# A change to a kernel

A Trainium2 kernel in raw Bass. Each change is traced through the code before it is run; then its result is given, and at the end why.

## The inputs

From the reference program:

~~~python
kernel_name = 'mk_audio_tower_d1_tok_audfeat2048_r4_e97e9c'
~~~

The reference program's inputs, by name, type and shape:

~~~text
x: float32 [128, 375, 512]
L0_attn_Wq: float32 [512, 512]
L0_attn_Wk: float32 [128, 512]
L0_attn_Wv: float32 [128, 512]
L0_attn_Wo: float32 [512, 512]
L0_ffn_gate_w: float32 [512, 8]
L0_ffn_w1: float32 [8, 512, 448]
L0_ffn_w2: float32 [8, 448, 512]
L0_ffn_w3: float32 [8, 512, 448]
L0_ffn_sw1: float32 [512, 448]
L0_ffn_sw2: float32 [448, 512]
L0_ffn_sw3: float32 [512, 448]
L0_ffn_expert_bias: float32 [8]
~~~

## The kernel

This version passes the check below. Parts that the changes do not touch are left out, as marked.

~~~python
from contextlib import ExitStack
import concourse.bass as bass
from concourse import mybir
F32 = mybir.dt.float32
F32R = mybir.dt.float32r
BF16 = mybir.dt.bfloat16
I32 = mybir.dt.int32
U32 = mybir.dt.uint32
ALU = mybir.AluOpType
ACT = mybir.ActivationFunctionType
AX = mybir.AxisListType
P = 128
PASSES = ((0, 0), (0, 1), (1, 0))
EPS = 1e-5
GROUP_TILES = 3
GROUP = GROUP_TILES * P
class Signal:
    def __init__(self, sem, per=1, batches=None):
        self.sem, self.per, self.batches = sem, per, batches
    def at(self, batch, k=None):
        j, off = batch
        if self.batches and isinstance(j, int) and 2 * j + off >= self.batches:
            j, off, k = 0, self.batches - 1, None
        value = 2 * self.per * j + (self.per * off + (self.per if k is None else k))
        return max(value, 0) if isinstance(value, int) else value
# ... lines 26 to 28 left out
    def of(self, batch):
        return self.sems[batch[1] % 2]
    def at(self, batch):
        value = 16 * self.per * batch[0] + 16 * self.per * (batch[1] // 2 + 1)
        return max(value, 0) if isinstance(value, int) else value
def back(batch, k):
    return (batch[0], batch[1] - k)
def audio_tower(nc, x, wq, wk, wv, wo, gate_w, w1, w2, w3, sw1, sw2, sw3, expert_bias, cos, sin, out):
    NB, C3, D = x.shape
    C = C3 // 3
    E, _, HID = w1.shape
    HD = 64
    NH = wq.shape[0] // HD
    NKV = wk.shape[0] // HD
    G = NH // NKV
    QKV = (NH + 2 * NKV) * HD
    QK = (NH + NKV) * HD
    KC = D // P
    HC = 4
# ... lines 48 to 51 left out
    ENTRY = 2
    NOWHERE = 1 << 22
    TILES = (2 * TOKENS - E) // P + E
    TRIPLES, PAIRS = (TILES - E) // 3, E
# ... lines 56 to 59 left out
    LAG = 3
    VW = HD + 1
    assert NB % 2 == 0 and D == 512 and HW * HC == HID and NH == 8 and NKV == 2
    REGIONS = -(-(E * CAP + GROUP) // P) * P
    routed = nc.dram_tensor("routed_entries", (REGIONS, ENTRY), F32).ap()
    normed = nc.dram_tensor("normed_rows", (TOKENS, D), F32).ap()
    with ExitStack() as ctx:
        def sem(name):
            return ctx.enter_context(nc.semaphore(name))
        def sbuf(name, shape, dt=F32, where=ctx):
            return where.enter_context(nc.sbuf_tensor(name, shape, dt))
# ... lines 71 to 74 left out
        ps = ctx.enter_context(nc.psum_tensor("ps", [P, 8, 512], F32))
        ident = sbuf("ident", [P, P])
        base = sbuf("base", [P, E])
        T = GROUP_TILES
        early = sbuf("early", [P, 2 * KC * HID])
        weights_raw = sbuf("weights_raw", [P, KC, D])
        entries = [sbuf(f"entries{p}", [P, T, ENTRY]) for p in range(2)]
        rows = [sbuf(f"rows{i}", [P, D]) for i in range(T)]
# ... lines 83 to 87 left out
        first_row = sbuf("first_row", [1, E])
        tiles_f = sbuf("tiles_f", [1, E])
        whole = sbuf("whole", [1, E])
        whole_i = sbuf("whole_i", [1, E], I32)
        spare = sbuf("spare", [1, 1])
        spare_i = sbuf("spare_i", [1, 1], I32)
        sums = [sbuf(f"sums{q}", [1, 2, 2 * E]) for q in range(2)]
        kinds = sbuf("kinds", [1, 2, E + 1])
        skip = sbuf("skip", [1, 2, E])
        THIRD = 16
        ONE_THIRD = float((1 << THIRD) // 3 + 1)
        assert TILES * ((1 << THIRD) // 3 + 1) < 1 << 24
        assert 2 * 3 * D + D == 2 * KC * HID
        raws = (early[:, 0:KC * HID].rearrange("p (k h) -> p k h", k=KC),
# ... lines 102 to 115 stand in the diff
        w2s = resident("w2s", [P, HC, D])
        TAIL = HID - 3 * P
        assert 2 * TAIL == P and HC == 4
        cos_t = sbuf("cos_t", [P, HD], F32, tower)
        sin_t = sbuf("sin_t", [P, HD], F32, tower)
        bias_t = sbuf("bias_t", [P, E], F32, tower)
        iota8 = sbuf("iota8", [P, E], F32, tower)
        tri = sbuf("tri", [P, P], BF16, tower)
        ones16 = sbuf("ones16", [P, P], BF16, tower)
        mhalf = sbuf("mhalf", [P, 1], F32, tower)
        tokf = sbuf("tokf", [P, 1], F32, tower)
        X = [early[:, p * 3 * D:(p + 1) * 3 * D].rearrange("p (a d) -> p a d", a=3) for p in range(2)]
        xn = early[:, 6 * D:7 * D]
# ... lines 129 to 135 stand in the diff
        x_scaled, qk_hi, qk_lo = signal("x_scaled"), signal("qk_hi"), signal("qk_lo")
        blanked = sem("blanked")
        QS = 1.0 / float(C) ** 0.25
        with ExitStack() as c0:
            EVEN = C // 16 * 16
            q_in, kv_in, o_in, w1_in, w3_in, w2_in, small_in, rest_in = (
                c0.enter_context(nc.semaphore(n)) for n in
                ("q_in", "kv_in", "o_in", "w1_in", "w3_in", "w2_in", "small_in", "rest_in"))
            s_const, s_const2, s_pe, s_hi, s_lo, s_set, s_empty = (
                c0.enter_context(nc.semaphore(n)) for n in
# ... lines 146 to 291 left out
        h2 = pair("h2", [P, D])
        y = pair("y", [P, D])
        yT = parts("yT", [P, KC, P])
        th = one("th", [P, HID])
        ga = one("ga", [P, HID])
        gb = one("gb", [P, HID])
        hT = parts("hT", [P, HC, P])
        h3 = pair("h3", [P, D])
        nl, ex, se, rse = one("nl", [P, 1]), one("ex", [P, E]), one("se", [P, 1]), one("rse", [P, 1])
        sc, met, v8, i8 = one("sc", [P, E]), one("met", [P, E]), one("v8", [P, E]), one("i8", [P, E], U32)
        i2 = one("i2", [P, 2])
        oh = one("oh", [P, 2, E])
        m16 = one("m16", [P, E], BF16)
        junk = one("junk", [P, E])
        posb = one("posb", [P, E])
        slotf = one("slotf", [P, 2])
        slot = pair("slot", [P, 2], I32)
        entry = [pair(f"entry{k}_", [P, ENTRY]) for k in range(2)]
        h3_out, y_out = (dma_signal(n) for n in ("h3_out", "y_out"))
        scattered = dma_signal("scattered", 2)
        wo_ps, xT_ps, vT_ps, eT_ps = signal("wo_ps"), signal("xT_ps"), signal("vT_ps"), signal("eT_ps", KC)
        q_ps, yT_ps, kv_ps = signal("q_ps"), signal("yT_ps"), signal("kv_ps")
        up_ps, qk_ps, rT_ps, hT_ps = signal("up_ps", 2), signal("qk_ps", KC), signal("rT_ps"), signal("hT_ps")
        s_ps, o_ps, pv_ps, aT_ps = signal("s_ps", 2), signal("o_ps"), signal("pv_ps", 2), signal("aT_ps")
        rank_ps, dn_ps = signal("rank_ps"), signal("dn_ps")
        xT_hi, vT_hi, yT_hi, v_sb, th_sb = (signal(n) for n in ("xT_hi", "vT_hi", "yT_hi", "v_sb", "th_sb"))
        ex_sb, e_sb, qkT_hi, hT_hi = signal("ex_sb"), signal("e_sb", KC), signal("qkT_hi"), signal("hT_hi")
# ... lines 319 to 324 left out
        rope_sb, nl_sb, ga_sb, gb_sb = signal("rope_sb", 3), signal("nl_sb"), signal("ga_sb"), signal("gb_sb")
        qkT_lo, hT_lo, pick, m16_sb = signal("qkT_lo"), signal("hT_lo"), signal("pick", 12), signal("m16_sb")
        rden_sb, attn_sb, rz_sb = signal("rden_sb", 2), signal("attn_sb", 2), signal("rz_sb")
        e_lo = signal("e_lo", KC)
        h3_sb, aT_lo, place = signal("h3_sb"), signal("aT_lo"), signal("place", 5)
# ... lines 330 to 332 left out
        def alone(eng):
            eng.sem_inc(past, 1)
# ... lines 335 to 352 left out
        RANKS = D - 2 * E
        CAPF = 50.0
        TANH = 1.0 / (16.0 * CAPF)
        with nc.Block() as block:
            @block.sync
            def _(sp):
# ... lines 359 to 361 left out
                def load(b):
# ... lines 363 to 366 left out
                    src = x[n] if isinstance(n, int) else x[bass.ds(n, 1)].rearrange("o c d -> (o c) d")
                    sp.dma_start(X[b[1] % 2][0:C, :, :],
                                 src.rearrange("(a c) d -> c a d", a=3)).then_inc(x_in.of(b), 16)
                def first_weights():
# ... lines 371 to 377 left out
                    for side in range(2):
                        sp.dma_start(raws[2][side * TAIL:(side + 1) * TAIL, 3, :],
                                     w2[0, 3 * P:HID, :]).then_inc(w_in[2].of((0, 0)), 16)
                def step(t, has, n):
                    f, g = back(t, 2), back(t, 3)
                    if n == NB:
                        first_weights()
                    if has(-1):
                        load(back(t, -1))
                    if has(2):
# ... lines 388 to 403 stand in the diff
            def _(pe):
                def turn(bank, src):
                    for k in range(KC):
                        last = nc.tensor.transpose(ps[:, bank, k * C:(k + 1) * C], src[0:C, k * P:(k + 1) * P],
                                                   ident[0:C, 0:C])
                    return last
                def step(t, has, n):
# ... lines 411 to 415 left out
                    def scores(i):
# ... lines 417 to 425 left out
                        for n_, (b, c) in enumerate(PASSES):
                            last = nc.tensor.matmul(ps[:, (i + 1) % 2, :], qk[b][0:C, 0, i * P:(i + 1) * P],
                                                    qk[c][0:C, 1, :], start=(n_ == 0), stop=(n_ == 2))
                        last.then_inc(qk_ps.sem, 1)
                    def turn_weights(j):
# ... lines 431 to 434 left out
                        for i in range(KC):
                            last = nc.tensor.transpose(ps[:, j % 2, i * P:(i + 1) * P], e[:, i, j * P:(j + 1) * P],
                                                       ident[:])
                        last.then_inc(eT_ps.sem, 1)
# ... lines 439 to 441 left out
                    def attend(kv):
                        pe.wait_ge(p_sb.sem, p_sb.at(f, kv + 1))
                        for j in range(G):
                            last = nc.tensor.matmul(ps[0:C, 7 - kv, j * VW:(j + 1) * VW],
# ... lines 446 to 451 stand in the diff
                    if has(3):
                        pe.wait_ge(tanh_sb.sem, tanh_sb.at(f))
                        product(pe, ps[0:C, 7, 0:HID], yT, w3s, P, 0, HID, yT_lo.sem, yT_lo.at(g)).then_inc(up_ps.sem, 1)
# ... lines 455 to 457 left out
                    if has(0):
                        pe.wait_ge(x_in.of(t), x_in.at(t))
                        pe.wait_ge(qkT_lo.sem, qkT_lo.at(f))
                        for k in range(KC):
                            last = nc.tensor.transpose(ps[:, 2, k * C:(k + 1) * C],
                                                       X[p][0:C, 2, k * P:(k + 1) * P], ident[0:C, 0:C])
                        last.then_inc(vT_ps.sem, 1)
                    if has(1):
                        pe.wait_ge(xn_sb.sem, xn_sb.at(a))
                        pe.wait_ge(place.sem, place.at(back(g, 1)))
                        turn(3, xn).then_inc(xT_ps.sem, 1)
                    if has(2):
                        pe.wait_ge(v_sb.sem, v_sb.at(f))
                        pe.wait_ge(gb_sb.sem, gb_sb.at(g))
                        attend(0)
                        pe.wait_ge(ga_sb.sem, ga_sb.at(g))
                        attend(1)
                    if has(1):
# ... lines 476 to 481 stand in the diff
                        for k in range(3):
                            nc.tensor.transpose(ps[:, 2, k * C:(k + 1) * C], gb[0:C, k * P:(k + 1) * P],
                                                ident[0:C, 0:C])
                        nc.tensor.transpose(ps[0:TAIL, 2, 3 * C:4 * C], gb[0:C, 3 * P:HID],
                                            ident[0:C, 0:C]).then_inc(hT_ps.sem, 1)
# ... lines 487 to 502 left out
                    if has(3):
                        pe.wait_ge(attn_sb.sem, attn_sb.at(f))
                        pe.wait_ge(hT_hi.sem, hT_hi.at(g))
                        for part in range(2):
                            for k in range(3):
                                down_part(k, part)
                        pe.wait_ge(hT_lo.sem, hT_lo.at(g))
                        for part in range(2):
                            down_part(3, part)
# ... lines 512 to 523 stand in the diff
                        pe.wait_ge(hT_lo.sem, hT_lo.at(g))
                        if has(0):
                            pe.wait_ge(vT_sb.sem, vT_sb.at(t))
                        for k in range(NH // 2 + 1):
                            last = nc.tensor.transpose(ps[:, 2 + k // 4, (k % 4) * C:(k % 4 + 1) * C],
                                                       rc[0:C, k * P:(k + 1) * P], ident[0:C, 0:C])
                        last.then_inc(rT_ps.sem, 1)
# ... lines 531 to 541 left out
                    if has(1):
# ... lines 543 to 546 left out
                        for kv in range(NKV):
                            r = slice(kv * HD, (kv + 1) * HD)
                            for i, (b, c) in enumerate(PASSES):
                                last = nc.tensor.matmul(ps[0:C, 5 + 2 * kv, 0:G * C], qkT[b][r, NH // 2, :],
# ... lines 551 to 564 left out
            def _(act):
# ... lines 566 to 576 left out
                def step(t, has, n):
# ... lines 578 to 614 left out
                    if has(0):
# ... lines 616 to 621 left out
                        for i in range(KC):
                            nc.scalar.activation(e[:, i, :], e[:, i, :], ACT.Copy,
                                                 scale=rz[:, i:i + 1]).then_inc(e_norm.sem, 1)
# ... lines 625 to 640 left out
                    if has(0):
# ... lines 642 to 645 left out
                        nc.scalar.activation(vT[0][:, :, :], vT_full[:, :, :], ACT.Copy).then_inc(vT_hi.sem, 1)
# ... lines 647 to 651 left out
                    if has(1):
                        act.wait_ge(rT_ps.sem, rT_ps.at(a))
                        act.wait_ge(s_ps.sem, s_ps.at(f))
                        nc.scalar.activation(qkT[0][:, 0:4, :], ps[:, 2, 0:4 * C].rearrange("p (k c) -> p k c", k=4),
# ... lines 656 to 661 stand in the diff
                    if has(1):
                        soften(0)
                    if has(0):
                        act.wait_ge(o_ps.sem, o_ps.at(t))
                        act.wait_ge(h2_sb.sem, h2_sb.at(f))
                        nc.scalar.activation(h[p][0:C, :], ps[0:C, 0, :], ACT.Copy).then_inc(h_sb.sem, 1)
# ... lines 668 to 682 stand in the diff
                            nc.vector.tensor_reduce(negmax[:, i:i + 1], ps[:, (i + 1) % 2, :], AX.X, ALU.max,
                                                    negate=True).then_inc(max_sb.sem, 1)
                    def weights_lo(j):
                        dve.wait_ge(e_hi.sem, e_hi.at(t, j + 1))
                        dve.wait_ge(o_ps.sem, o_ps.at(a))
                        nc.vector.tensor_tensor(e_cut[1][:, j, :], ps[:, j % 2, :], e_cut[0][:, j, :].bitcast(F32),
                                                ALU.subtract).then_inc(e_lo.sem, 1)
                    def normalise(kv):
# ... lines 691 to 693 left out
                        nc.vector.reciprocal(rd_v, av[:, :, HD]).then_inc(rden_sb.sem, 1)
                        dve.wait_ge(rden_sb.sem, rden_sb.at(f, kv + 1))
                        dve.wait_ge(aT_ps.sem, aT_ps.at(g))
                        nc.vector.tensor_tensor(attn[0:C, kv * G:(kv + 1) * G, :], av[:, :, 0:HD],
                                                rd_v[:, :, None].to_broadcast([C, G, HD]),
                                                ALU.mult).then_inc(attn_sb.sem, 1)
                    def chosen(ins):
                        ins.then_inc(pick.sem, 1)
                        c[0] += 1
                        dve.wait_ge(pick.sem, pick.at(g, c[0]))
# ... lines 704 to 709 stand in the diff
                        dve.wait_ge(st1_sb.sem, st1_sb.at(a))
                        alone(dve)
                        nc.vector.bn_aggr(ag1[0:C, :], st1[0:C, :]).then_inc(ag1_sb.sem, 1)
                    if has(3):
                        dve.wait_ge(th_sb.sem, th_sb.at(g))
# ... lines 715 to 719 left out
                    if has(1):
                        dve.wait_ge(rs1_sb.sem, rs1_sb.at(a))
# ... lines 722 to 745 stand in the diff
                    if has(0):
                        dve.wait_ge(e_sb.sem, e_sb.at(t))
                        dve.wait_ge(e_norm.sem, e_norm.at(a))
                        nc.vector.reciprocal(rz[:, :], total[:, :]).then_inc(rz_sb.sem, 1)
# ... lines 750 to 776 stand in the diff
                    if has(1):
                        dve.wait_ge(rT_ps.sem, rT_ps.at(f))
# ... lines 779 to 782 left out
                        nc.vector.tensor_tensor(rc[0:C, :].rearrange("p (h d) -> p h d", h=heads),
                                                flat.rearrange("p (h d) -> p h d", h=heads),
                                                cos_t[0:C, None, :].to_broadcast([C, heads, HD]),
                                                ALU.mult).then_inc(rope_sb.sem, 1)
# ... lines 787 to 805 left out
                    if has(2):
                        dve.wait_ge(rs2_sb.sem, rs2_sb.at(f))
                        dve.wait_ge(y_out.of(back(f, 2)), y_out.at(back(f, 2)))
                        nc.vector.tensor_scalar(y[pf][0:C, :], h2[pf][0:C, :], ag2[0:C, 0:1], rs2[0:C, :],
                                                ALU.subtract, ALU.mult).then_inc(y_sb.sem, 1)
                    if has(1):
                        dve.wait_ge(qkT_hi.sem, qkT_hi.at(a))
                        nc.vector.tensor_tensor(qkT[1][:, 0:4, :], ps[:, 2, 0:4 * C].rearrange("p (k c) -> p k c", k=4),
# ... lines 814 to 877 stand in the diff
                then(nc.vector.tensor_copy(sums[0][:, :, E:2 * E], kinds[:, :, 0:E]))
                upto = running(2)
                then(nc.vector.tensor_scalar(skip[:, 0, :], triples, -float(GROUP), float(CAP), ALU.mult, ALU.add))
                then(nc.vector.tensor_tensor(skip[:, 1, :], kinds[:, 0, 1:E + 1], triples, ALU.subtract))
                then(nc.vector.tensor_scalar(skip[:, 1, :], skip[:, 1, :], float(GROUP), float(CAP), ALU.mult, ALU.add))
# ... lines 883 to 903 left out
            def _(pool):
# ... lines 905 to 922 left out
                def step(t, has, n):
# ... lines 924 to 926 left out
                    if has(0):
# ... lines 928 to 930 left out
                        nc.gpsimd.tensor_tensor(out=vT[1][:, :, 0:C], in0=vT_full[:, :, :],
                                                in1=vT[0][:, :, 0:C].bitcast(F32),
                                                op=ALU.subtract).then_inc(vT_lo.sem, 1)
                    if has(1):
                        pool.wait_ge(rope_sb.sem, rope_sb.at(a))
                        pool.wait_ge(rT_ps.sem, rT_ps.at(f))
                        alone(pool)
                        nc.gpsimd.tensor_tensor(out=rc[0:C, :], in0=rc[0:C, :], in1=rsn[0:C, :],
# ... lines 939 to 944 stand in the diff
                            alone(pool)
                        cut_scores(back(t, -1))
                    if has(3):
                        if n == LAG:
                            pool.wait_ge(blanked, 16)
                        pool.wait_ge(pick.sem, pick.at(g))
                        pool.wait_ge(place.sem, place.at(g))
# ... lines 952 to 959 left out
                for i in range(T):
                    nc.gpsimd.indirect_dma_start(
                        rows[i][:], None, normed, bass.IndirectOffsetOnAxis(
                            ap=entries[0][:, i, 0:1].bitcast(I32), axis=0),
                        bounds_check=pool.to_reg(TOKENS - 1), oob_is_err=False).then_inc(rows_in[i], 16)
        tower.close()
        with ExitStack() as c2:
            def pair(name, shape, dt=F32):
                return [sbuf(f"{name}{p}", shape, dt, c2) for p in range(2)]
            FULL = 3
            BLOCKS = FULL + 1
            assert 2 * TAIL == P and T == 3
# ... lines 972 to 978 stand in the diff
            th, ga, vb = (sbuf(n, [P, GROUP], F32, c2) for n in ("eth", "ega", "evb"))
            gb = pair("egb", [P, GROUP])
            uT = [sbuf("uT_hi", [P, BLOCKS, GROUP], F32R, c2), sbuf("uT_lo", [P, FULL, GROUP], F32R, c2)]
            res = [sbuf(f"res{i}", [P, D], F32, c2) for i in range(T)]
            def tiles(name, per=1):
# ... lines 984 to 993 stand in the diff
                return 2 if isinstance(j, int) and off >= TRIPLES else T
            def tile_of(group, i):
# ... lines 996 to 1020 left out
            with nc.Block() as block:
                @block.sync
                def _(sp):
                    def at(table, group):
                        n = 2 * group[0] + group[1]
                        return table[0:1, n:n + 1] if isinstance(n, int) else table[0:1, bass.ds(n, 1)]
# ... lines 1027 to 1136 left out
                def _(act):
                    def split_up(group, n):
                        act.wait_ge(w_in[n].of(group), w_in[n].at(group))
                        act.wait_ge(u_ps.sem, u_ps.at(block_of(back(group, 2), FULL)))
                        nc.scalar.activation(W13[group[1] % 2][0][:, :, n * HID:(n + 1) * HID], raws[n][:],
                                             ACT.Copy).then_inc(w_hi[n].sem, 1)
# ... lines 1143 to 1146 left out
                    def scale_rows(group, i):
                        act.wait_ge(rows_in[i], landed(group))
                        nc.scalar.activation(rows[i][:], rows[i][:], ACT.Copy,
                                             scale=entries[group[1] % 2][:, i, 1:2]).then_inc(scaled.sem, 1)
# ... lines 1151 to 1154 left out
                    def tanh(group, c, n=P):
# ... lines 1156 to 1159 left out
                        nc.scalar.activation(th[0:n, 0:m], ps[0:n, 2 + 2 * (c % 2), 0:m], ACT.Tanh,
                                             scale=0.5).then_inc(th_sb.sem, 1)
# ... lines 1162 to 1165 left out
                    def small_end(group, after, left):
                        tanh(group, 3, TAIL)
                        act.wait_ge(gb_sb.sem, gb_sb.at(back(block_of(group, FULL), BLOCKS)))
                        nc.scalar.activation(vb[0:TAIL, 0:P * size(group)], ps[TAIL:P, 4, 0:P * size(group)], ACT.Copy).then_inc(vb_sb.sem, 1)
# ... lines 1170 to 1172 left out
                        if left:
                            rows_hi(after, 1)
                            split_down(after)
                            if size(after) > 2:
                                rows_hi(after, 2)
# ... lines 1178 to 1187 stand in the diff
                        if size(group) == 2:
                            tanh(group, 0)
                            if left:
                                split_up(after, 0)
# ... lines 1192 to 1220 left out
                def _(dve):
# ... lines 1222 to 1229 left out
                    def split_up(group, n):
                        part = slice(n * HID, (n + 1) * HID)
                        w = W13[group[1] % 2]
                        dve.wait_ge(w_hi[n].sem, w_hi[n].at(group))
                        nc.vector.tensor_tensor(w[1][:, :, part], raws[n][:], w[0][:, :, part].bitcast(F32),
                                                ALU.subtract).then_inc(w_lo[n].sem, 1)
# ... lines 1236 to 1267 left out
                    def inner_lo(group, c):
# ... lines 1269 to 1274 left out
                        else:
                            nc.vector.tensor_tensor(uT[0][TAIL:P, c, 0:m], gb[c % 2][0:TAIL, 0:m],
                                                    uT[0][0:TAIL, c, 0:m].bitcast(F32),
                                                    ALU.subtract).then_inc(uT_lo.sem, 1)
# ... lines 1279 to 1281 left out
                        dve.wait_ge(added.sem, added.at(earlier(group, i)))
                        nc.vector.tensor_copy(res[i][:], ps[:, RES_BANK[i], :]).then_inc(res_sb.sem, 1)
                    def work(group, first, left):
# ... lines 1285 to 1292 stand in the diff
                            split_down(group)
                        for c in range(FULL):
                            gate(group, c)
                            if left and c < 2 and size(group) == 2:
# ... lines 1297 to 1385 left out
~~~

## The check

Each version is built for the chip and then run in the instruction-level simulator with its race detector on. The run must end, and the outputs must be finite and agree with the reference within bounds. A version can fail by a data race, a semaphore race, a deadlock, NaN or inf, wrong values, a read of memory that it has not written, or a refusal by the build. The simulator fills memory that was never written with NaN and refuses most reads of bytes that still belong to an earlier tile.

## Change 1, to the kernel above

~~~diff
--- before.py
+++ after.py
@@ -102,14 +102,22 @@
                 early[:, KC * HID:2 * KC * HID].rearrange("p (k h) -> p k h", k=KC), weights_raw[:, :, :])
         def pair_of(name, per=1):
             return DmaSignal(*(sem(f"{name}_{p}") for p in range(2)), per)
+        mixed = sbuf("mixed", [P, 2 * KC * 2 * HID], F32R)
+        assert 2 * KC * QKV + 2 * KC * P == 2 * KC * 2 * HID
+        first_up = [mixed[:, q * KC * 2 * HID:(q + 1) * KC * 2 * HID].rearrange("p (k h) -> p k h", k=KC) for q in range(2)]
         entries_in = pair_of("entries_in")
         rows_in = [sem(f"rows_in_{i}") for i in range(T)]
         w_in = [pair_of("w_in0"), pair_of("w_in1", 2), pair_of("w_in2", 3)]
         tables = sem("tables")
+        scaled = Signal(sem("t_scaled"))
+        w_hi, w_lo = ([Signal(sem(f"{part}{n}")) for n in range(3)] for part in ("w_hi", "w_lo"))
         tower = ctx.enter_context(ExitStack())
         def resident(name, shape):
             return (sbuf(name + "_hi", shape, F32R, tower), sbuf(name + "_lo", shape, F32R, tower))
-        wqkv = resident("wqkv", [P, KC, QKV])
+        wqkv = [mixed[:, q * KC * QKV:(q + 1) * KC * QKV].rearrange("p (k h) -> p k h", k=KC) for q in range(2)]
+        TAIL_OF_WQKV = 2 * KC * QKV
+        vT = [mixed[:, TAIL_OF_WQKV + q * KC * P:TAIL_OF_WQKV + q * KC * P + KC * C].rearrange("p (k c) -> p k c", k=KC)
+              for q in range(2)]
         woT = resident("woT", [P, KC, D])
         w1g = resident("w1g", [P, KC, HG])
         w3s = resident("w3s", [P, KC, HID])
@@ -129,7 +137,6 @@
         qk_high = [sbuf(f"qk_high{p}", [P, 2, D], F32R, tower) for p in range(2)]
         qk_low = sbuf("qk_low", [P, 2, D], F32R, tower)
         vaug = sbuf("vaug", [P, NKV, VW], F32, tower)
-        vT = [sbuf(f"vT_{part}", [P, KC, C], F32R, tower) for part in ("high", "low")]
         BLANK = next(n for n in range(120, 0, -1) if REGIONS // P % n == 0)
         blank = sbuf("blank", [P, BLANK, ENTRY], F32, tower)
         x_in = dma_signal("x_in")
@@ -388,16 +395,17 @@
                         sp.wait_ge(y_sb.sem, y_sb.at(f))
                         alone(sp)
                         sp.dma_start(rows_of(normed, f), y[f[1] % 2][0:C, :]).then_inc(y_out.of(f), 16)
+                    if n == NB + LAG - 1:
+                        for b in ((0, NB - 2), (0, NB - 1)):
+                            sp.wait_ge(y_out.of(b), y_out.at(b))
+                            sp.wait_ge(scattered.of(b), scattered.at(b))
+                        sp.dma_start(entries[0][:], routed[0:GROUP, :].rearrange(
+                            "(p i) c -> p i c", p=P)).then_inc(entries_in.of((0, 0)), 16)
                     if has(3):
                         sp.wait_ge(h3_sb.sem, h3_sb.at(g))
                         alone(sp)
                         sp.dma_start(rows_of(out, g), h3[g[1] % 2][0:C, :]).then_inc(h3_out.of(g), 16)
                 each_step(sp, step)
-                for b in ((0, NB - 2), (0, NB - 1)):
-                    sp.wait_ge(y_out.of(b), y_out.at(b))
-                    sp.wait_ge(scattered.of(b), scattered.at(b))
-                sp.dma_start(entries[0][:], routed[0:GROUP, :].rearrange(
-                    "(p i) c -> p i c", p=P)).then_inc(entries_in.of((0, 0)), 16)
                 for b in ((0, NB - 2), (0, NB - 1)):
                     sp.wait_ge(h3_out.of(b), h3_out.at(b))
             @block.tensor
@@ -446,6 +454,14 @@
                                                     prob[0:C, kv, j * C:(j + 1) * C], vaug[0:C, kv, :],
                                                     start=True, stop=True)
                         last.then_inc(pv_ps.sem, 1)
+                    def rank():
+                        pe.wait_ge(m16_sb.sem, m16_sb.at(g))
+                        pe.wait_ge(aT_lo.sem, aT_lo.at(f))
+                        nc.tensor.matmul(ps[0:C, 3, RANKS:RANKS + E], tri[0:C, 0:C], m16[0:C, :],
+                                         start=True, stop=True)
+                        nc.tensor.matmul(ps[:, 3, RANKS + E:RANKS + 2 * E], ones16[0:C, :], m16[0:C, :],
+                                         start=True, stop=True).then_inc(rank_ps.sem, 1)
+                    end = n == NB + LAG - 1
                     if has(0):
                         scores(0)
                         scores(1)
@@ -476,6 +492,8 @@
                         pe.wait_ge(yT_lo.sem, yT_lo.at(g))
                         pe.wait_ge(xT_hi.sem, xT_hi.at(a))
                         product(pe, ps[0:C, 4, :], xT, wqkv, P, 0, D, xT_lo.sem, xT_lo.at(a)).then_inc(q_ps.sem, 1)
+                    if end:
+                        rank()
                     if has(3):
                         pe.wait_ge(gb_sb.sem, gb_sb.at(g))
                         pe.wait_ge(vT_sb.sem, vT_sb.at(t))
@@ -512,12 +530,8 @@
                         for k in range(3):
                             last = down_part(k, 0, c=1, last=(k == 2))
                         last.then_inc(dn_ps.sem, 1)
-                        pe.wait_ge(m16_sb.sem, m16_sb.at(g))
-                        pe.wait_ge(aT_lo.sem, aT_lo.at(f))
-                        nc.tensor.matmul(ps[0:C, 3, RANKS:RANKS + E], tri[0:C, 0:C], m16[0:C, :],
-                                         start=True, stop=True)
-                        nc.tensor.matmul(ps[:, 3, RANKS + E:RANKS + 2 * E], ones16[0:C, :], m16[0:C, :],
-                                         start=True, stop=True).then_inc(rank_ps.sem, 1)
+                        if not end:
+                            rank()
                     if has(1):
                         pe.wait_ge(rope_add.sem, rope_add.at(a))
                         pe.wait_ge(aT_lo.sem, aT_lo.at(f))
@@ -656,6 +670,12 @@
                                              ACT.Copy)
                         nc.scalar.activation(qkT[0][:, 4, :], ps[:, 3, 0:C], ACT.Copy).then_inc(qkT_hi.sem, 1)
                     if has(2):
+                        if n == NB + LAG - 2:
+                            act.wait_ge(kv_ps.sem, kv_ps.at((0, NB - 1)))
+                            for u in range(2):
+                                act.wait_ge(w_in[u].of((0, 0)), w_in[u].at((0, 0)))
+                                nc.scalar.activation(first_up[0][:, :, u * HID:(u + 1) * HID], raws[u],
+                                                     ACT.Copy).then_inc(w_hi[u].sem, 1)
                         act.wait_ge(yT_ps.sem, yT_ps.at(f))
                         act.wait_ge(up_ps.sem, up_ps.at(g))
                         hi_part(yT, 4).then_inc(yT_hi.sem, 1)
@@ -668,15 +688,54 @@
                     if has(1):
                         soften(1)
                 each_step(act, step)
+                for i in range(T):
+                    act.wait_ge(rows_in[i], 16)
+                    nc.scalar.activation(rows[i][:], rows[i][:], ACT.Copy,
+                                         scale=entries[0][:, i, 1:2]).then_inc(scaled.sem, 1)
             @block.vector
             def _(dve):
                 def lo_part(dst, bank):
                     return nc.vector.tensor_tensor(dst[1][:, :, 0:C], ps[:, bank, 0:KC * C].rearrange(
                         "p (k c) -> p k c", k=KC), dst[0][:, :, 0:C].bitcast(F32), ALU.subtract)
+                done = [0]
+                def then(ins):
+                    ins.then_inc(tables, 1)
+                    done[0] += 1
+                    dve.wait_ge(tables, done[0])
+                def whole_part(dst_i, dst, src, factor, shift):
+                    if factor is not None:
+                        then(nc.vector.tensor_scalar(dst, src, factor, None, ALU.mult))
+                        src = dst
+                    then(nc.vector.tensor_copy(dst_i, src))
+                    then(nc.vector.tensor_scalar(dst_i, dst_i, shift, None, ALU.logical_shift_right))
+                    then(nc.vector.tensor_copy(dst, dst_i))
+                def running(rows_):
+                    for q, by in enumerate((1, 2, 4)):
+                        src, dst = sums[q % 2], sums[1 - q % 2]
+                        then(nc.vector.tensor_tensor(dst[:, 0:rows_, E:2 * E], src[:, 0:rows_, E:2 * E],
+                                                     src[:, 0:rows_, E - by:2 * E - by], ALU.add))
+                    return sums[1]
+                triples, pairs = kinds[:, 0, 0:E], kinds[:, 1, 0:E]
+                def count_tiles():
+                    then(nc.vector.tensor_tensor(tiles_f[:], base[0:1, :], first_row[:], ALU.subtract))
+                    then(nc.vector.tensor_scalar(tiles_f[:], tiles_f[:], float(P - 1), None, ALU.add))
+                    whole_part(whole_i[:], tiles_f[:], tiles_f[:], None, P.bit_length() - 1)
+                    whole_part(whole_i[:], triples, tiles_f[:], ONE_THIRD, THIRD)
+                def count_groups():
+                    then(nc.vector.scalar_tensor_tensor(tiles_f[:], triples, -3.0, tiles_f[:], ALU.mult, ALU.add))
+                    then(nc.vector.tensor_scalar(pairs, tiles_f[:], 0.5, None, ALU.is_gt))
+                    then(nc.vector.tensor_reduce(spare[:], pairs, AX.X, ALU.add))
+                    then(nc.vector.tensor_scalar(spare[:], spare[:], -1.0, float(PAIRS), ALU.mult, ALU.add))
+                    whole_part(spare_i[:], spare[:], spare[:], ONE_THIRD, THIRD)
+                    whole_part(whole_i[:], whole[:], triples, None, 1)
+                    then(nc.vector.tensor_copy(sums[0][:, 0, E:2 * E], whole[:]))
+                    upto = running(1)
+                    then(nc.vector.tensor_scalar(upto[:, 0, E:2 * E], upto[:, 0, E:2 * E], spare[:, 0:1], None, ALU.min))
                 def step(t, has, n):
                     a, f, g = back(t, 1), back(t, 2), back(t, 3)
                     pa, pf, pg = a[1] % 2, f[1] % 2, g[1] % 2
                     c = [0]
+                    end = n == NB + LAG - 1
                     def maxima(k):
                         for i in (2 * k, 2 * k + 1):
                             dve.wait_ge(qk_ps.sem, qk_ps.at(t, i + 1))
@@ -704,6 +763,62 @@
                     def placed(ins, k):
                         ins.then_inc(place.sem, 1)
                         dve.wait_ge(place.sem, place.at(g, k))
+                    def gated():
+                        dve.wait_ge(ex_sb.sem, ex_sb.at(g))
+                        nc.vector.scalar_tensor_tensor(ga[0:C, :], th[0:C, :], 1.0, ps[0:C, 6, 0:HID],
+                                                       ALU.add, ALU.mult).then_inc(ga_sb.sem, 1)
+                        dve.wait_ge(ga_sb.sem, ga_sb.at(g))
+                        dve.wait_ge(up_ps.sem, up_ps.at(g))
+                        dve.wait_ge(hT_ps.sem, hT_ps.at(back(g, 1)))
+                        nc.vector.scalar_tensor_tensor(gb[0:C, :], ga[0:C, :], 0.5, ps[0:C, 7, 0:HID],
+                                                       ALU.mult, ALU.mult).then_inc(gb_sb.sem, 1)
+                    def scored():
+                        dve.wait_ge(place.sem, place.at(back(g, 1)))
+                        chosen(nc.vector.reciprocal(rse[0:C, :], se[0:C, :]))
+                        chosen(nc.vector.tensor_scalar(sc[0:C, :], ex[0:C, :], rse[0:C, :], None, ALU.mult))
+                        chosen(nc.vector.tensor_tensor(met[0:C, :], sc[0:C, :], bias_t[0:C, :], ALU.add))
+                        alone(dve)
+                        chosen(nc.vector.max(v8[0:C, :], met[0:C, :]))
+                    def picked():
+                        alone(dve)
+                        chosen(nc.vector.max_index(i8[0:C, :], v8[0:C, :], met[0:C, :]))
+                        chosen(nc.vector.tensor_copy(i2[0:C, :], i8[0:C, 0:2]))
+                        for k in range(2):
+                            chosen(nc.vector.tensor_scalar(oh[0:C, k, :], iota8[0:C, :], i2[0:C, k:k + 1], None,
+                                                           ALU.is_equal))
+                        dve.wait_ge(rank_ps.sem, rank_ps.at(back(g, 1)))
+                        nc.vector.tensor_tensor(m16[0:C, :], oh[0:C, 0, :], oh[0:C, 1, :],
+                                                ALU.add).then_inc(m16_sb.sem, 1)
+                    def inner():
+                        dve.wait_ge(hT_hi.sem, hT_hi.at(g))
+                        nc.vector.tensor_tensor(hT[1][:, 0:3, 0:C],
+                                                ps[:, 2, 0:3 * C].rearrange("p (k c) -> p k c", k=3),
+                                                hT[0][:, 0:3, 0:C].bitcast(F32), ALU.subtract)
+                        nc.vector.tensor_tensor(hT[0][TAIL:P, 3, 0:C], ps[0:TAIL, 2, 3 * C:4 * C],
+                                                hT[0][0:TAIL, 3, 0:C].bitcast(F32),
+                                                ALU.subtract).then_inc(hT_lo.sem, 1)
+                    def summed():
+                        dve.wait_ge(dn_ps.sem, dn_ps.at(g))
+                        dve.wait_ge(h3_out.of(back(g, 2)), h3_out.at(back(g, 2)))
+                        nc.vector.tensor_tensor(h3[pg][0:C, :], ps[0:C, 6, :], h2[pg][0:C, :],
+                                                ALU.add).then_inc(h3_sb.sem, 1)
+                    def entered():
+                        dve.wait_ge(scattered.of(back(g, 2)), scattered.at(back(g, 2)))
+                        for k in range(2):
+                            chosen(nc.vector.scalar_tensor_tensor(junk[0:C, :], sc[0:C, :], 1.0, oh[0:C, k, :],
+                                                                  ALU.mult, ALU.mult, accum_out=entry[k][pg][0:C, 1:2]))
+                        chosen(nc.vector.tensor_scalar(tokf[:], tokf[:], float(C), None, ALU.add))
+                        for k in range(2):
+                            last = nc.vector.tensor_copy(entry[k][pg][0:C, 0:1].bitcast(I32), tokf[0:C, :])
+                        chosen(last)
+                    def ranked():
+                        dve.wait_ge(rank_ps.sem, rank_ps.at(g))
+                        placed(nc.vector.tensor_tensor(posb[0:C, :], ps[0:C, 3, RANKS:RANKS + E], base[0:C, :], ALU.add), 1)
+                        placed(nc.vector.tensor_tensor(base[:, :], ps[:, 3, RANKS + E:RANKS + 2 * E], base[:, :], ALU.add), 2)
+                        for k in range(2):
+                            placed(nc.vector.scalar_tensor_tensor(junk[0:C, :], posb[0:C, :], 1.0, oh[0:C, k, :],
+                                                                  ALU.mult, ALU.mult, accum_out=slotf[0:C, k:k + 1]), 3 + k)
+                        placed(nc.vector.tensor_copy(slot[pg][0:C, :], slotf[0:C, :]), 5)
                     if has(1):
                         dve.wait_ge(h_sb.sem, h_sb.at(a))
                         nc.vector.bn_stats(st1[0:C, :], h[pa][0:C, :]).then_inc(st1_sb.sem, 1)
@@ -722,24 +837,12 @@
                         dve.wait_ge(xT_ps.sem, xT_ps.at(f))
                         nc.vector.tensor_scalar(xn[0:C, :], h[pa][0:C, :], ag1[0:C, 0:1], rs1[0:C, :],
                                                 ALU.subtract, ALU.mult).then_inc(xn_sb.sem, 1)
-                    if has(3):
-                        dve.wait_ge(ex_sb.sem, ex_sb.at(g))
-                        nc.vector.scalar_tensor_tensor(ga[0:C, :], th[0:C, :], 1.0, ps[0:C, 6, 0:HID],
-                                                       ALU.add, ALU.mult).then_inc(ga_sb.sem, 1)
-                        dve.wait_ge(ga_sb.sem, ga_sb.at(g))
-                        dve.wait_ge(up_ps.sem, up_ps.at(g))
-                        dve.wait_ge(hT_ps.sem, hT_ps.at(back(g, 1)))
-                        nc.vector.scalar_tensor_tensor(gb[0:C, :], ga[0:C, :], 0.5, ps[0:C, 7, 0:HID],
-                                                       ALU.mult, ALU.mult).then_inc(gb_sb.sem, 1)
+                    if has(3) and not end:
+                        gated()
                     if has(0):
                         maxima(1)
-                    if has(3):
-                        dve.wait_ge(place.sem, place.at(back(g, 1)))
-                        chosen(nc.vector.reciprocal(rse[0:C, :], se[0:C, :]))
-                        chosen(nc.vector.tensor_scalar(sc[0:C, :], ex[0:C, :], rse[0:C, :], None, ALU.mult))
-                        chosen(nc.vector.tensor_tensor(met[0:C, :], sc[0:C, :], bias_t[0:C, :], ALU.add))
-                        alone(dve)
-                        chosen(nc.vector.max(v8[0:C, :], met[0:C, :]))
+                    if has(3) and not end:
+                        scored()
                     if has(1):
                         dve.wait_ge(xT_hi.sem, xT_hi.at(a))
                         lo_part(xT, 3).then_inc(xT_lo.sem, 1)
@@ -750,27 +853,13 @@
                     if has(2):
                         normalise(0)
                         normalise(1)
-                    if has(3):
-                        alone(dve)
-                        chosen(nc.vector.max_index(i8[0:C, :], v8[0:C, :], met[0:C, :]))
-                        chosen(nc.vector.tensor_copy(i2[0:C, :], i8[0:C, 0:2]))
-                        for k in range(2):
-                            chosen(nc.vector.tensor_scalar(oh[0:C, k, :], iota8[0:C, :], i2[0:C, k:k + 1], None,
-                                                           ALU.is_equal))
-                        dve.wait_ge(rank_ps.sem, rank_ps.at(back(g, 1)))
-                        nc.vector.tensor_tensor(m16[0:C, :], oh[0:C, 0, :], oh[0:C, 1, :],
-                                                ALU.add).then_inc(m16_sb.sem, 1)
+                    if has(3) and not end:
+                        picked()
                     if has(2):
                         dve.wait_ge(aT_hi.sem, aT_hi.at(f))
                         lo_part(aT, 3).then_inc(aT_lo.sem, 1)
-                    if has(3):
-                        dve.wait_ge(hT_hi.sem, hT_hi.at(g))
-                        nc.vector.tensor_tensor(hT[1][:, 0:3, 0:C],
-                                                ps[:, 2, 0:3 * C].rearrange("p (k c) -> p k c", k=3),
-                                                hT[0][:, 0:3, 0:C].bitcast(F32), ALU.subtract)
-                        nc.vector.tensor_tensor(hT[0][TAIL:P, 3, 0:C], ps[0:TAIL, 2, 3 * C:4 * C],
-                                                hT[0][0:TAIL, 3, 0:C].bitcast(F32),
-                                                ALU.subtract).then_inc(hT_lo.sem, 1)
+                    if has(3) and not end:
+                        inner()
                     if has(0):
                         weights_lo(0)
                         weights_lo(1)
@@ -814,64 +903,33 @@
                                                 qkT[0][:, 0:4, :].bitcast(F32), ALU.subtract)
                         nc.vector.tensor_tensor(qkT[1][:, 4, :], ps[:, 3, 0:C], qkT[0][:, 4, :].bitcast(F32),
                                                 ALU.subtract).then_inc(qkT_lo.sem, 1)
-                    if has(3):
-                        dve.wait_ge(dn_ps.sem, dn_ps.at(g))
-                        dve.wait_ge(h3_out.of(back(g, 2)), h3_out.at(back(g, 2)))
-                        nc.vector.tensor_tensor(h3[pg][0:C, :], ps[0:C, 6, :], h2[pg][0:C, :],
-                                                ALU.add).then_inc(h3_sb.sem, 1)
-                    if has(3):
-                        dve.wait_ge(scattered.of(back(g, 2)), scattered.at(back(g, 2)))
-                        for k in range(2):
-                            chosen(nc.vector.scalar_tensor_tensor(junk[0:C, :], sc[0:C, :], 1.0, oh[0:C, k, :],
-                                                                  ALU.mult, ALU.mult, accum_out=entry[k][pg][0:C, 1:2]))
-                        chosen(nc.vector.tensor_scalar(tokf[:], tokf[:], float(C), None, ALU.add))
-                        for k in range(2):
-                            last = nc.vector.tensor_copy(entry[k][pg][0:C, 0:1].bitcast(I32), tokf[0:C, :])
-                        chosen(last)
+                    if has(3) and not end:
+                        summed()
+                    if has(3) and not end:
+                        entered()
                     if has(2):
                         dve.wait_ge(yT_hi.sem, yT_hi.at(f))
                         lo_part(yT, 4).then_inc(yT_lo.sem, 1)
-                    if has(3):
-                        dve.wait_ge(rank_ps.sem, rank_ps.at(g))
-                        placed(nc.vector.tensor_tensor(posb[0:C, :], ps[0:C, 3, RANKS:RANKS + E], base[0:C, :], ALU.add), 1)
-                        placed(nc.vector.tensor_tensor(base[:, :], ps[:, 3, RANKS + E:RANKS + 2 * E], base[:, :], ALU.add), 2)
-                        for k in range(2):
-                            placed(nc.vector.scalar_tensor_tensor(junk[0:C, :], posb[0:C, :], 1.0, oh[0:C, k, :],
-                                                                  ALU.mult, ALU.mult, accum_out=slotf[0:C, k:k + 1]), 3 + k)
-                        placed(nc.vector.tensor_copy(slot[pg][0:C, :], slotf[0:C, :]), 5)
+                        if n == NB + LAG - 2:
+                            dve.wait_ge(w_hi[1].sem, 1)
+                            nc.vector.tensor_tensor(first_up[1][:, :, HID:2 * HID], raws[1],
+                                                    first_up[0][:, :, HID:2 * HID].bitcast(F32),
+                                                    ALU.subtract).then_inc(w_lo[1].sem, 1)
+                    if has(3) and not end:
+                        ranked()
+                    if end:
+                        dve.wait_ge(ex_sb.sem, ex_sb.at(g))
+                        scored()
+                        picked()
+                        entered()
+                        ranked()
+                        gated()
+                        count_tiles()
+                        inner()
+                        count_groups()
+                        summed()
                 each_step(dve, step)
-                done = [0]
-                def then(ins):
-                    ins.then_inc(tables, 1)
-                    done[0] += 1
-                    dve.wait_ge(tables, done[0])
-                def whole_part(dst_i, dst, src, factor, shift):
-                    if factor is not None:
-                        then(nc.vector.tensor_scalar(dst, src, factor, None, ALU.mult))
-                        src = dst
-                    then(nc.vector.tensor_copy(dst_i, src))
-                    then(nc.vector.tensor_scalar(dst_i, dst_i, shift, None, ALU.logical_shift_right))
-                    then(nc.vector.tensor_copy(dst, dst_i))
-                def running(rows_):
-                    for q, by in enumerate((1, 2, 4)):
-                        src, dst = sums[q % 2], sums[1 - q % 2]
-                        then(nc.vector.tensor_tensor(dst[:, 0:rows_, E:2 * E], src[:, 0:rows_, E:2 * E],
-                                                     src[:, 0:rows_, E - by:2 * E - by], ALU.add))
-                    return sums[1]
-                triples, pairs = kinds[:, 0, 0:E], kinds[:, 1, 0:E]
-                then(nc.vector.tensor_tensor(tiles_f[:], base[0:1, :], first_row[:], ALU.subtract))
-                then(nc.vector.tensor_scalar(tiles_f[:], tiles_f[:], float(P - 1), None, ALU.add))
-                whole_part(whole_i[:], tiles_f[:], tiles_f[:], None, P.bit_length() - 1)
-                whole_part(whole_i[:], triples, tiles_f[:], ONE_THIRD, THIRD)
-                then(nc.vector.scalar_tensor_tensor(tiles_f[:], triples, -3.0, tiles_f[:], ALU.mult, ALU.add))
-                then(nc.vector.tensor_scalar(pairs, tiles_f[:], 0.5, None, ALU.is_gt))
-                then(nc.vector.tensor_reduce(spare[:], pairs, AX.X, ALU.add))
-                then(nc.vector.tensor_scalar(spare[:], spare[:], -1.0, float(PAIRS), ALU.mult, ALU.add))
-                whole_part(spare_i[:], spare[:], spare[:], ONE_THIRD, THIRD)
-                whole_part(whole_i[:], whole[:], triples, None, 1)
-                then(nc.vector.tensor_copy(sums[0][:, 0, E:2 * E], whole[:]))
-                upto = running(1)
-                then(nc.vector.tensor_scalar(upto[:, 0, E:2 * E], upto[:, 0, E:2 * E], spare[:, 0:1], None, ALU.min))
+                upto = sums[1]
                 then(nc.vector.tensor_tensor(whole[:], upto[:, 0, E:2 * E], upto[:, 0, E - 1:2 * E - 1], ALU.subtract))
                 then(nc.vector.scalar_tensor_tensor(triples, whole[:], -2.0, triples, ALU.mult, ALU.add))
                 then(nc.vector.scalar_tensor_tensor(pairs, whole[:], 3.0, pairs, ALU.mult, ALU.add))
@@ -939,6 +997,12 @@
                                                 op=ALU.add).then_inc(rope_add.sem, 1)
                     if has(2):
                         rstd(f, ag2, ve2, rs2, ag2_sb, ve2_sb, rs2_sb, y_sb)
+                        if n == NB + LAG - 2:
+                            pool.wait_ge(w_hi[0].sem, 1)
+                            alone(pool)
+                            nc.gpsimd.tensor_tensor(out=first_up[1][:, :, 0:HID], in0=raws[0],
+                                                    in1=first_up[0][:, :, 0:HID].bitcast(F32),
+                                                    op=ALU.subtract).then_inc(w_lo[0].sem, 1)
                     if has(-1):
                         if has(2):
                             pool.wait_ge(y_sb.sem, y_sb.at(f))
@@ -972,7 +1036,7 @@
             TURN_BANK = (0, 1, 5)
             RES_BANK = (6, 7, 4)
             HALF = HID + TAIL
-            W13 = [[sbuf(f"up_{part}{p}", [P, KC, 2 * HID], F32R, c2) for part in ("hi", "lo")] for p in range(2)]
+            W13 = [first_up, [sbuf(f"up_{part}", [P, KC, 2 * HID], F32R, c2) for part in ("hi", "lo")]]
             W2 = [[sbuf(f"down_{part}{p}", [P, BLOCKS, D], F32R, c2) for part in ("hi", "lo")] for p in range(2)]
             goal = pair("goal", [P, T], I32)
             rT = [sbuf(f"rT_{part}", [P, KC, GROUP], F32R, c2) for part in ("hi", "lo")]
@@ -984,10 +1048,9 @@
                 return Signal(c2.enter_context(nc.semaphore(name)), per)
             added = tiles("added", 16)
             rT_ps, u_ps, d_ps = tiles("t_rT_ps"), tiles("t_u_ps", 2), tiles("t_d_ps")
-            scaled, rT_hi, th_sb, vb_sb, uT_hi = (tiles("t_" + n) for n in ("scaled", "rT_hi", "th_sb", "vb_sb", "uT_hi"))
+            rT_hi, th_sb, vb_sb, uT_hi = (tiles("t_" + n) for n in ("rT_hi", "th_sb", "vb_sb", "uT_hi"))
             goal_sb = tiles("goal_sb")
             rT_lo, ga_sb, gb_sb, uT_lo, res_sb = (tiles("t_" + n) for n in ("rT_lo", "ga_sb", "gb_sb", "uT_lo", "res_sb"))
-            w_hi, w_lo = [tiles(f"w_hi{n}") for n in range(3)], [tiles(f"w_lo{n}") for n in range(3)]
             cleared = c2.enter_context(nc.semaphore("cleared"))
             def size(group):
                 j, off = group
@@ -1178,10 +1241,6 @@
                     def work(group, first, left):
                         after = back(group, -1)
                         if first:
-                            split_up(group, 0)
-                            split_up(group, 1)
-                            for i in range(size(group)):
-                                scale_rows(group, i)
                             for i in range(size(group)):
                                 rows_hi(group, i)
                             split_down(group)
@@ -1285,8 +1344,6 @@
                         after = back(group, -1)
                         if first:
                             goals(group)
-                            split_up(group, 0)
-                            split_up(group, 1)
                             for i in range(size(group)):
                                 rows_lo(group, i)
                         if size(back(group, 1)) > 2:
~~~

### Trace

1. The hunks in order.
- Setup: `mixed` [P, 2*KC*2*HID] in F32R, with views `first_up`, `wqkv` and `vT`. `scaled`, `w_hi` and `w_lo` move to the outer scope, and the old `vT` buffers go.
- SP: the load of `entries[0]` moves into step NB+2, ahead of the last `h3_out`.
- PE: `rank()` is named and, at `end`, is issued before the hT transposes.
- ACT: at step NB+1, two copies into `first_up[0]`. After the steps, three row scalings.
- DVE: the table helpers move up and the has(3) blocks become functions, reordered at `end`. `count_tiles` and `count_groups` go between them, and a subtraction into `first_up[1]` is added at NB+1.
- Pool: a subtraction into `first_up[1]`.
- Second phase: `W13[0]` is `first_up`. The first group's `split_up` and `scale_rows` go.

2. Shapes. `2 * TAIL == P` gives TAIL 64 and HID 448. NH = 8 and NKV = 2 give QKV = 768, and KC = 4. The assert reads 2·4·768 + 2·4·128 = 7168 against 2·4·2·448 = 7168, so it holds. `first_up[0]` is columns 0 to 3583 and `first_up[1]` is 3584 to 7167. `wqkv` occupies 0 to 3071 and 3072 to 6143; `vT` begins at 6144 and 6656, each 4C ≤ 512 long. The views do not overlap within one role.

3. Space. The tower trades 24576 + 32C bytes for 28672, a growth of 4096 − 32C per partition. The second phase trades two 14336-byte buffers for the same 28672. `mixed` is allocated before `tower`, so it outlives `tower.close()`. The total cannot be formed because many allocations are left out; the growth is under 4 KiB and shrinks with C.

4. Can `first_up[0]` be overwritten while PE still reads `wqkv`? ACT at n = NB+1 does `act.wait_ge(kv_ps.sem, kv_ps.at((0, NB - 1)))`, the value NB. That increment belongs to PE's step NB; the q product for batch NB−1 is printed in the same step. The kv product line is left out, but `wqkv` has 512 q columns and 256 kv columns, so its name covers the remainder. The Trainium skill's TensorE page states that matmuls complete in program order, so every older `wqkv` read is finished. No has(1) exists at NB+1.

5. Columns 6144 to 7167 hold `vT`. Its last writers are ACT (`vT_hi`) and Pool (`vT_lo`) in step NB−1, and its reader is the o product of that step, older on PE than the kv product of step NB. DVE and Pool write there only after `w_hi[1]` or `w_hi[0]` reaches 1, which ACT raises after `kv_ps`. The chain closes for both writers.

6. Are `raws[0]` and `raws[1]` loaded? SP calls `first_weights()` at n == NB and ACT waits `w_in[u].at((0, 0))`: 16 for w_in0, 32 for w_in1. The waits that guard X and xn inside `first_weights` are left out, and the diff does not touch them. DVE and Pool read the raws after `w_hi`, so they inherit the load. Legality: all operands are SBUF and start at partition 0; Pool touches no PSUM.

7. Does the pair of new waits at NB+1 form a loop? Pool issues `rstd` first, then waits `w_hi[0]`; ACT's split needs only `kv_ps` and the DMA. DVE waits `w_hi[1]` after `yT_hi`, and ACT puts the split before yT_hi. Nothing printed ahead of ACT's split needs Pool's later scatter. No loop appears.

8. End order, n = NB+2, g = NB−1. DVE waits `ex_sb`, then `scored` (picks 1 to 4), `picked` (5 to 8), `entered` (9 to 12), `ranked` (places 1 to 5). The counts equal 12 and 5, in the same order as before. `scored` used to rely on `gated`'s `ex_sb` wait; the explicit one replaces it. `slot[pg]` and `entry[..][pg]` are guarded by the `scattered` wait in `entered`, still ahead of `ranked`.

9. Could PE block? `ranked` needs `rank_ps`; `rank()` needs `m16_sb` from `picked` and `aT_lo.at(f)`. f = NB is clamped by `at` to the last batch, already reached. PE issues `rank()` before `pe.wait_ge(gb_sb.sem, gb_sb.at(g))`, and DVE issues `gated` after `ranked`. With rank left in its old place the two would wait on each other; the move closes it. Then gb leads to hT_ps, hT_hi, `inner`, hT_lo, the down products, dn_ps and `summed`, in queue order on both sides.

10. Bank 3 at `end`: xT, aT and the fifth rT block belong to has(1) or has(2), which are false. `aT_lo` covers the last DVE read of aT, and the older `ranked` read ended before `m16_sb`, through `placed`. Banks 6 and 7 are read by `gated` before gb_sb, and the hT and down work on PE waits for gb_sb. No collision is seen.

11. SP at NB+2 waits `scattered` of NB−2 and NB−1. The latter comes from Pool after `pick` and `place` of g, both raised before `summed`. DVE's `summed` waits `h3_out` of NB−3, issued in step NB. Thus SP's late h3 store blocks nobody. `routed` is read after both parities of scatter, and `normed` is gathered after both parities of `y_out`.

12. Tables. `count_tiles` reads `base` after place 2 was waited. The increments of `tables` keep their sequence through `done`. `running(1)` writes sums[1], sums[0], sums[1], so `upto = sums[1]` is the same buffer. `inner` and `summed` touch none of these tensors.

13. Row scaling in the tower. ACT waits `rows_in[i]` ≥ 16. Pool's gather uses `entries[0]`, so its own entries wait, on a left-out line, precedes; ACT's scale column inherits that order. The three increments of `scaled` equal those of the removed loop for a group of size 3. The gather's target and its initial contents are unchanged.

14. Second phase. `w_hi[0]`, `w_hi[1]`, `w_lo[0]` and `w_lo[1]` each stand at 1, which `Signal.at((0, 0))` gives. Pool's `w_lo[0]` increment and later DVE ones lie in different Blocks. `W13[0][0]` and `[1]` are hi and lo as before. `rows_hi`, `split_down` and `goals` remain in the first-group branch.

15. Weighing: the riskiest access is the overwrite of `wqkv` and `vT` at NB+1, closed by the `kv_ps` wait with PE order; next the `end` reordering, closed by `rank()` moving ahead of the gb_sb wait. What remains open is space and semaphore counts, which cannot be summed. The forecast is a pass.

Verdict before the run: it passes the check (chance of passing: 82 in 100).

### Result

The version passed the check. It also gave the right result on a Trainium2 chip.

## Why change 1 passed

A near version failed with a data race:

~~~text
RaceCondition: Single-core race (core 0)
WRITE(se) without proper synchronization with prior op READ(se) which is DVE instruction #6789, but this WRITE is only synchronized with DVE instructions through #6788.
Prior Instruction I-4780 : DVE Reciprocal wait:S[place]>=635 out=[dt.float32@rse_set:[[1, 125], [1, 1]]] in=[dt.float32@se_set:[[1, 125], [1, 1]]]  update:S[pick]++1
Current Instruction I-3455 : ACT Activation wait:S[pick]>=1524 out=[dt.float32@ex_set:[[8, 125], [1, 8]], dt.float32@se_set:[[1, 125], [1, 1]]] in=[dt.float32@ps_set+3520:[[4096, 125], [1, 8]], dt.float32@nl_set:[[1, 125], [1, 1]], 1, 0] func=ActivationFunctionType.Exp  update:S[ex_sb]++1
~~~

From that version to this one:

~~~diff
--- before.py
+++ after.py
@@ -919,4 +919,5 @@
                         ranked()
                     if end:
+                        dve.wait_ge(ex_sb.sem, ex_sb.at(g))
                         scored()
                         picked()
~~~

The easiest break was the reorder at `end`. In every other step `gated` runs ahead of `scored`, and its `dve.wait_ge(ex_sb.sem, ex_sb.at(g))` also orders the reads of `se` and `ex` in `scored` after ACT's Exp. At `end`, `gated` comes after `ranked`, so `scored` would start with only `dve.wait_ge(place.sem, place.at(back(g, 1)))`. That concerns the previous batch's placement and says nothing of the new Exp. The added `dve.wait_ge(ex_sb.sem, ex_sb.at(g))` before `scored()` supplies the order.

The near version differs by exactly that line. Its message names the pair: I-4780, the Reciprocal reading `se`, waits `S[place]>=635`, which is 5·127. I-3455, the Exp writing `se`, waits `S[pick]>=1524`, which is 12·127. Both thresholds mean the first 127 batches are done, so both instructions serve the following batch and neither waits for the other. The Reciprocal could read the previous batch's `se`. The rule comes from the code and the message: a consumer moved ahead of the wait that ordered it needs another wait that orders it after its producer.

The other possible break, PE and DVE waiting on each other, is closed by `if end:` with `rank()` ahead of `pe.wait_ge(gb_sb.sem, gb_sb.at(g))`.

The trace in hindsight. The forecast was right. Step 8 decided it: "`scored` used to rely on `gated`'s `ex_sb` wait; the explicit one replaces it" is the very point the near version fails on, though step 15 ranked the `wqkv` overwrite and the PE order above it. Step 9's reading of the `rank()` move agrees with the code. Steps 4, 5 and 13 rest partly on left-out lines: the kv product, the o product and Pool's wait for the entries. The pass settles, for the simulator, the doubts over space and semaphore counts in step 15; the chip's correct result was reported separately.

To carry over. When blocks on one engine are reordered for a special last step, list the waits each moved block inherited from the block that used to precede it, and check that each consumer still waits for its producer's current batch.
